# Moving the first two permutation spreads from the vector engine to the scalar engine, with a new semaphore, and issuing scores ahead of the value product on the tensor engine

A Trainium2 kernel in raw Bass, reviewed for correctness before it was run.

## The reference

~~~python
import numpy as np
import jax
import jax.numpy as jnp
def _softmax(x, axis=-1):
    return jax.nn.softmax(x, axis=axis)
def _gelu(x):
    return jax.nn.gelu(x, approximate=True)
def _silu(x):
    return jax.nn.silu(x)
def _sigmoid(x):
    return jax.nn.sigmoid(x)
def _layernorm(x, axis=-1, eps=1e-05):
    m = jnp.mean(x, axis=axis, keepdims=True)
    v = jnp.var(x, axis=axis, keepdims=True)
    return (x - m) / jnp.sqrt(v + eps)
def _scatter_add(tgt, idx, src, axis=0):
    return tgt.at[idx].add(src)
def _segment_sum(src, seg, n):
    return jax.ops.segment_sum(src, seg, n)
kernel_name = 'mk_flamingo_gated_d1_seqx_r4_7d5304'
def setup_inputs(seed: int=0):
    np.random.seed(seed)
    _w = jnp.asarray
    def _rec_inputs():
        import jax
        import jax.numpy as jnp
        _rk = jax.random.key(seed)
        x = -0.0002928 + 1 * jax.random.normal(jax.random.fold_in(_rk, 1), (16, 128, 256), jnp.float32)
        _lenS = 128 - jax.random.randint(jax.random.fold_in(_rk, 7), (16,), 0, max(1, 128 // 4) + 1, jnp.int32)
        _lenS2 = 128 - jax.random.randint(jax.random.fold_in(_rk, 8), (16,), 0, max(1, 128 // 4) + 1, jnp.int32)
        _ctx_1024P = jax.random.normal(jax.random.fold_in(_rk, 11), (16, 16, 256), jnp.float32)
        _ctx_1024c = jax.random.dirichlet(jax.random.fold_in(_rk, 511), 0.3 * jnp.ones((16,), jnp.float32), (16, 128))
        _ctx_1024t = jnp.einsum('bsk,bkd->bsd', _ctx_1024c, _ctx_1024P)
        _ctx_1024t = _ctx_1024t * jax.lax.rsqrt(jnp.mean(jnp.square(_ctx_1024t)) + 1e-12) * 0.953939
        ctx_1024 = -1.39393e-06 + 0.999914 * (_ctx_1024t + 0.3 * jax.random.normal(jax.random.fold_in(_rk, 611), (16, 128, 256), jnp.float32))
        _g = jax.random.normal(jax.random.fold_in(_rk, 9001), (2, 1), jnp.float32)
        _g = jnp.sign(_g) * jnp.maximum(jnp.abs(_g), 1.0) + (_g == 0) * 1.0
        g_xattn = _g[0]
        g_ffn = _g[1]
        return (x, ctx_1024, g_xattn, g_ffn)
    x, ctx_1024, g_xattn, g_ffn = _rec_inputs()
    def _L0_xattn_setup():
        import jax, jax.numpy as jnp
        import numpy as np
        NUM_HEADS = 16
        key = jax.random.key(seed)
        ks = jax.random.split(key, 8)
        B, S, E = (2, 512, 256)
        std = 0.02
        return {'q': jax.random.normal(ks[0], (B, S, E), dtype=jnp.float32), 'k': jax.random.normal(ks[1], (B, S, E), dtype=jnp.float32), 'v': jax.random.normal(ks[2], (B, S, E), dtype=jnp.float32), 'Wq': jax.random.normal(ks[3], (E, E), dtype=jnp.float32) * std, 'Wk': jax.random.normal(ks[4], (E, E), dtype=jnp.float32) * std, 'Wv': jax.random.normal(ks[5], (E, E), dtype=jnp.float32) * std, 'Wo': jax.random.normal(ks[6], (E, E), dtype=jnp.float32) * std, 'bo': jnp.zeros((E,), dtype=jnp.float32)}
    _L0_xattn_all = _L0_xattn_setup()
    _L0_xattn_in = {k: v for k, v in _L0_xattn_all.items() if k in ('Wq', 'Wk', 'Wv', 'Wo', 'bo')}
    del _L0_xattn_all
    def _L0_ffn_setup():
        import jax, jax.numpy as jnp
        import numpy as np
        DM = 256
        NEXPERTS = 32
        EXPERTSETS = 4
        EXPERTSIZE = 32
        BATCH, SEQ = (4, 512)
        key = jax.random.key(seed)
        k0, k1, k2, k3 = jax.random.split(key, 4)
        scale = 0.02
        x = jax.random.normal(k0, (BATCH, SEQ, DM), jnp.float32)
        controller = jax.random.normal(k1, (DM, NEXPERTS, EXPERTSETS), jnp.float32) * scale
        f1 = jax.random.normal(k2, (DM, NEXPERTS, EXPERTSETS, EXPERTSIZE), jnp.float32) * scale
        bias = jnp.zeros((NEXPERTS, EXPERTSETS, EXPERTSIZE), jnp.float32)
        f2 = jax.random.normal(k3, (NEXPERTS, EXPERTSETS, EXPERTSIZE, DM), jnp.float32) * scale
        return {'x': x, 'controller': controller, 'f1': f1, 'bias': bias, 'f2': f2}
    _L0_ffn_all = _L0_ffn_setup()
    _L0_ffn_in = {k: v for k, v in _L0_ffn_all.items() if k in ('controller', 'f1', 'bias', 'f2')}
    del _L0_ffn_all
    return {'x': x, 'ctx_1024': ctx_1024, 'g_xattn': g_xattn, 'g_ffn': g_ffn, 'L0_xattn_Wq': _L0_xattn_in['Wq'], 'L0_xattn_Wk': _L0_xattn_in['Wk'], 'L0_xattn_Wv': _L0_xattn_in['Wv'], 'L0_xattn_Wo': _L0_xattn_in['Wo'], 'L0_xattn_bo': _L0_xattn_in['bo'], 'L0_ffn_controller': _L0_ffn_in['controller'], 'L0_ffn_f1': _L0_ffn_in['f1'], 'L0_ffn_bias': _L0_ffn_in['bias'], 'L0_ffn_f2': _L0_ffn_in['f2']}
def reference(x, ctx_1024, g_xattn, g_ffn, L0_xattn_Wq, L0_xattn_Wk, L0_xattn_Wv, L0_xattn_Wo, L0_xattn_bo, L0_ffn_controller, L0_ffn_f1, L0_ffn_bias, L0_ffn_f2):
    import jax
    import jax.numpy as jnp
    def _L0_xattn_ref(q, k, v, Wq, Wk, Wv, Wo, bo):
        import jax, jax.numpy as jnp
        import numpy as np
        NUM_HEADS = 16
        B, S, E = q.shape
        H = NUM_HEADS
        D = E // H
        Q = (q @ Wq.T).reshape(B, S, H, D).transpose(0, 2, 1, 3)
        K = (k @ Wk.T).reshape(B, S, H, D).transpose(0, 2, 1, 3)
        V = (v @ Wv.T).reshape(B, S, H, D).transpose(0, 2, 1, 3)
        scores = jnp.einsum('bhsd,bhtd->bhst', Q, K)
        causal = jnp.tril(jnp.ones((S, S), dtype=bool))
        scores = jnp.where(causal, scores, -jnp.inf)
        scores = scores / np.sqrt(D).astype(np.float32)
        attn = jax.nn.softmax(scores, axis=-1)
        out = jnp.einsum('bhst,bhtd->bhsd', attn, V)
        out = out.transpose(0, 2, 1, 3).reshape(B, S, E)
        return out @ Wo.T + bo
    def _L0_ffn_ref(x, controller, f1, bias, f2):
        import jax, jax.numpy as jnp
        import numpy as np
        DM = 256
        NEXPERTS = 32
        EXPERTSETS = 4
        EXPERTSIZE = 32
        BATCH, SEQ = (4, 512)
        B, L, d = x.shape
        t = controller.shape[1]
        g = L // t
        grouped = x.reshape(B, g, t, d)
        logits = jnp.einsum('bgtd,des->bgtes', grouped, controller)
        tie = jnp.linspace(0.0, 1e-06, t, dtype=logits.dtype).reshape(t, 1, 1)
        logits = logits + tie
        perm = (logits == jnp.max(logits, axis=-3, keepdims=True)).astype(x.dtype)
        perm = jax.lax.stop_gradient(perm)
        dispatched = jnp.einsum('bgtd,bgtes->bgesd', grouped, perm)
        inner = jax.nn.relu(jnp.einsum('bgesd,desf->bgesf', dispatched, f1) + bias)
        intermediate = jnp.einsum('bgesf,esfd->bgesd', inner, f2)
        out = jnp.einsum('bgesd,bgtes->bgtd', intermediate, perm)
        return out.reshape(B, L, d)
    x = x + jnp.tanh(g_xattn[0]) * _L0_xattn_ref(_layernorm(x, axis=-1), ctx_1024, ctx_1024, L0_xattn_Wq, L0_xattn_Wk, L0_xattn_Wv, L0_xattn_Wo, L0_xattn_bo)
    x = x + jnp.tanh(g_ffn[0]) * _L0_ffn_ref(_layernorm(x, axis=-1), L0_ffn_controller, L0_ffn_f1, L0_ffn_bias, L0_ffn_f2)
    return x
_drawn_inputs = setup_inputs
def setup_inputs(seed=0):
    import zlib
    import numpy as np
    out = dict(_drawn_inputs(seed))
    spreads = {'L0_xattn_bo': (0.0, 0.1), 'L0_ffn_bias': (0.0, 0.553)}
    factors = {'L0_xattn_Wq': 8.0, 'L0_xattn_Wk': 8.0}
    for name, (base, spread) in spreads.items():
        noise = np.random.default_rng([zlib.crc32(name.encode()), seed]).standard_normal(out[name].shape)
        drawn = base * np.exp(spread * noise) if base else spread * noise
        out[name] = jnp.asarray(drawn.astype(out[name].dtype))
    for name, factor in factors.items():
        out[name] = (out[name] * factor).astype(out[name].dtype)
    return out
~~~

## The kernel before

This version passed the check below.

Parts that the change does not touch are left out, as marked.

~~~python
from contextlib import ExitStack
import concourse.bass as bass
from concourse import mybir
F32 = mybir.dt.float32
F32R = mybir.dt.float32r
I32 = mybir.dt.int32
BF16 = mybir.dt.bfloat16
ALU = mybir.AluOpType
ACT = mybir.ActivationFunctionType
AX_X = mybir.AxisListType.X
P = 128
NB = 16
E = 256
KH = E // P
H = 16
D = E // H
HC = 4
NC = H // HC
DP = 32
VP = 3 * D
NE, NS, F = 32, 4, 32
SLOTS = NE * NS
T = 32
NG = P // T
GROUPS = NB * NG
HR = 4
NG2 = NB // 2
CH = NB * NC
LT = 8
LA = 10
SLOTS_N = 4 * NB + 17
PARTS = 3
XL = ((0, 2), (2, 4), (4, 8), (8, 12), (12, 16))
TERMS = 6
SROWS = TERMS * D
TROWS = SROWS + PARTS
COPIES = TERMS * 16
STACKS = 4
CR = 4
VR = 3
PR = 4
PAIRS = NE // 2
HALF = P // 2
BIAS_SETS = 4
SENT = (0, 1, 3, 4, 6, 7, 9, 10)
KEPT = tuple(p for p in range(PAIRS) if p not in SENT)
EXPERTS = tuple(e for p in range(PAIRS) for e in
                ((SENT.index(p) // 2 + 4 * (SENT.index(p) % 2), SENT.index(p) // 2 + 4 * (SENT.index(p) % 2) + 8) if p in SENT
                 else (PAIRS + 2 * KEPT.index(p), PAIRS + 2 * KEPT.index(p) + 1)))
YR = 4
OVER = 4 * KH * E * 2 + (1 + 2 * 3) * KH * P - 4 * P
G2 = GROUPS // 2
YK = NB // 2 * 2 * E
SHUT = -3.0e38
RSTD_STAGES = 13
EPS = 1e-5
RSQRT_SEED = float(0x5F3759DF)
NEG = -(2.0 ** 100)
def build(nc, x, ctxT, wattn, gbo, ctrl, wexp, constf, out):
    with ExitStack() as ctx, ExitStack() as early, ExitStack() as routing:
        def sb(name, shape, dt=F32):
            return ctx.enter_context(nc.sbuf_tensor(name, shape, dt))
        def sb_att(name, shape, dt=F32):
            return early.enter_context(nc.sbuf_tensor(name, shape, dt))
        def sem(name):
            return ctx.enter_context(nc.semaphore(name))
        banks = ctx.enter_context(nc.psum_tensor("banks", [P, 8, 512], F32))
# ... lines 68 to 93 left out
        hb = sb("hb", [P, HR, 2 * GROUPS])
        parity = sb("parity", [P, 2])
        shut = sb("shut", [P, 2])
        bm = sb("bm", [P, 2, NE])
# ... lines 98 to 124 left out
        permb = routing.enter_context(nc.sbuf_tensor("permb", [P, 2, 2, 2, HALF], F32R))
        routing.enter_context(nc.sbuf_tensor("over_others", [P, OVER], F32))
        rh = routing.enter_context(nc.sbuf_tensor("rh", [P, 4, E], F32R))
        rl = routing.enter_context(nc.sbuf_tensor("rl", [P, 4, E], F32R))
# ... lines 129 to 144 left out
        y_rows = nc.dram_tensor("y_rows", (HALF, GROUPS, E), F32).ap()
# ... lines 146 to 187 left out
        v_ready = sem("v_ready")
        s_done = sem("s_done")
        max_ready = sem("max_ready")
        mask_placed = sem("mask_placed")
        np_step = sem("np_step")
        np_ready = sem("np_ready")
        nT_done = sem("nT_done")
        nT_ready = sem("nT_ready")
        rows_loaded = [sem(f"rows_loaded{i}") for i in range(2)]
        t_done = sem("t_done")
        p_ready = sem("p_ready")
        pz_ready = sem("pz_ready")
        av_done = sem("av_done")
        rsum_ready = sem("rsum_ready")
        on_ready = sem("on_ready")
        onh_ready = sem("onh_ready")
        onl_ready = sem("onl_ready")
        y_done = sem("y_done")
        xb_ready = sem("xb_ready")
        x1_ready = sem("x1_ready")
        rn_ready = sem("rn_ready")
        rh_ready = sem("rh_ready")
        rl_ready = sem("rl_ready")
        rT_done = sem("rT_done")
        rT_ready = sem("rT_ready")
        lg_done = sem("lg_done")
        lt_ready = sem("lt_ready")
        gmax_ready = sem("gmax_ready")
        perm_ready = sem("perm_ready")
        pm_done = sem("pm_done")
        pm_ready = sem("pm_ready")
        d_done = sem("d_done")
        d_kept = sem("d_kept")
        d_kept_dve = sem("d_kept_dve")
        parity_step = sem("parity_step")
        bm_ready = sem("bm_ready")
        h_done = sem("h_done")
        h_ready_act = sem("h_ready_act")
        h_ready_dve = sem("h_ready_dve")
        e_done = sem("e_done")
        y_loaded = [sem(f"y_loaded{i}") for i in range(2)]
        y_sent = [sem(f"y_sent{i}") for i in range(YR)]
        y_kept_act = sem("y_kept_act")
        y_kept_dve = sem("y_kept_dve")
        yT_done = sem("yT_done")
        ys_ready = [sem(f"ys_ready{i}") for i in range(2)]
        c_done = sem("c_done")
        yo_ready = sem("yo_ready")
        BS, BT, BO, BA, BB = bank[0:2], bank[2:4], bank[4:6], bank[6], bank[7]
        K, Q, V, WO = 0, 1, 2, 3
        block = ctx.enter_context(nc.Block())
        @block.sync
        def _(sp):
            def load_x(i):
                lo, hi = XL[i]
                sp.dma_start(xs[:, lo:hi, :], x[lo:hi].rearrange("b s e -> s b e")).then_inc(x_loaded[i], 16)
            def load_context(g):
                if g >= 2:
                    sp.wait_ge(c_ready, g - 1)
                sp.dma_start(cT[:, g % 2], ctxT[2 * g:2 * g + 2].rearrange("b p k t -> p b k t"))\
                    .then_inc(ctx_loaded[g % 2], 16)
            def stack(st, at, g, parts, i, ready, stacked):
                sp.wait_ge(ready, g + 1)
# ... lines 251 to 328 left out
            def send_rows(q):
                p = SENT[q]
                first = EXPERTS[2 * p]
                for t in range(2):
                    if t == 0:
                        sp.wait_ge(y_kept_act, p + 1)
                    else:
                        sp.wait_ge(y_kept_dve, p + 1)
                    for c in range(2):
# ... lines 338 to 369 left out
        def _(pool):
# ... lines 371 to 425 left out
            def rows_high(b):
                pool.wait_ge(rn_ready, b + 1)
                if b >= 4:
                    pool.wait_ge(d_done, b - 3)
                pool.tensor_copy(rh[:, b % 4], xn[:, b % 4]).then_inc(rh_ready, 1)
            pool.wait_ge(ident_loaded, 16)
# ... lines 432 to 439 left out
            for n in range(SLOTS_N):
                s, g = n % 8, n // 8
                if n == 3 or s % 4 == 0 and 1 <= n // 4 - 1 < NB:
                    split_max(n // 4 - 1 if n > 3 else 0)
                if 0 <= n - LT < CH:
                    drop_above(n - LT)
# ... lines 446 to 457 left out
                if n == CH - 8:
                    pool.wait_ge(consts_loaded, 16)
                    pool.tensor_tensor(parity[:, :], groupmask[:, 0:2], groupmask[:, 2:4], ALU.add).then_inc(parity_step, 1)
                    pool.wait_ge(parity_step, 1)
                    pool.tensor_scalar(shut[:, :], parity[:, :], -1.0, -SHUT, ALU.add, ALU.mult).then_inc(parity_step, 1)
                    pool.wait_ge(small_loaded, 16)
                    for k in range(2):
# ... lines 465 to 478 left out
            def biases(q):
# ... lines 480 to 482 left out
                for c in range(2):
                    last = pool.tensor_scalar(bm[:, c, q * n:(q + 1) * n], wx[:, q * n:(q + 1) * n, KH * P + E],
                                              parity[:, c:c + 1], shut[:, c:c + 1], ALU.mult, ALU.add)
                last.then_inc(bm_ready, 1)
            pool.wait_ge(parity_step, 2)
            for q in range(BIAS_SETS):
                biases(q)
        @block.tensor
        def _(pe):
# ... lines 492 to 506 left out
            def project_k(g, o, to):
                if o == 0:
                    pe.wait_ge(c_ready, g + 1)
                project(to, K, cTh[:, g % CR], cTl[:, g % CR], o, k_done if o == KH - 1 else None)
            def project_q(g, o, to):
                if o == 0:
                    pe.wait_ge(xTh_ready, g + 1)
                    pe.wait_ge(xTl_ready, g + 1)
                project(to, Q, xTh, xTl, o, q_done if o == KH - 1 else None)
            def project_rows(to, high, low, m, done):
                parts = [(src[:, i, :], wt[:, m, i, :])
# ... lines 518 to 535 left out
            def heads(n):
                o, e = (n % NC) // 2, n % 2
                return n // NC, [(4 * e + j) * 2 + o for j in range(HC)]
            def scores(n):
                b, idx = heads(n)
                g = b // 2
# ... lines 542 to 545 left out
                if n < 2:
                    pe.matmul(to[:, :], identb, causal, start=True, stop=False, skip_group_check=True)
                else:
                    pe.wait_ge(mask_placed, n - 1)
                for j, h in enumerate(idx):
# ... lines 551 to 574 left out
            def weigh_v(n):
                b, (o, e) = n // NC, ((n % NC) // 2, n % 2)
                if n % NC == 0:
                    pe.wait_ge(v_ready, b + 1)
                    if b >= 2:
                        pe.wait_ge(on_ready, b - 1)
                pe.wait_ge(pz_ready, n + 1)
                window = slice(D * (1 - e), D * (1 - e) + DP)
                for at, kind in ((0, "v"), (E, "ones")):
                    for j in range(HC):
                        left = va[:, b % VR, o * 8 + 4 * e + j, window] if kind == "v" else ones[:, window]
                        last = pe.matmul(BO[b % 2][j * DP:(j + 1) * DP, at + o * P:at + (o + 1) * P], left,
                                         pT[:, n % PR, j * P:(j + 1) * P], start=(e == 0 and at == 0), stop=(e == 1),
                                         tile_position=(0, j * DP), skip_group_check=True)
                last.then_inc(av_done, 1)
            BR, BL, BP = bank[0], bank[1], (bank[2], bank[7])
            BD = ((bank[3], bank[6]), (bank[4], bank[5]))
            def transpose_r(b):
                pe.wait_ge(rn_ready, b + 1)
                for h in range(KH):
                    last = pe.transpose(BR[:, h * P:(h + 1) * P], xn[:, b % 4, h * P:(h + 1) * P], ident)
                last.then_inc(rT_done, 1)
            def logits(b):
                pe.wait_ge(rT_ready, b + 1)
                if b >= 1:
                    pe.wait_ge(lt_ready, b)
                for h in range(KH):
                    last = pe.matmul(BL[:, 0:P], ctrl_sb[:, h, :], rT[:, h, :], start=(h == 0), stop=(h == KH - 1))
                last.then_inc(lg_done, 1)
            def spread(b):
                pe.wait_ge(perm_ready, b + 1)
                if b >= 2:
                    pe.wait_ge(pm_ready, b - 1)
                pe.transpose(BP[b % 2][:, 0:P], permT[:, b, :], ident).then_inc(pm_done, 1)
            def gather(b):
                k = b % 2
                pe.wait_ge(pm_ready, b + 1)
                pe.wait_ge(rl_ready, b + 1)
                if b >= 2:
                    pe.wait_ge(d_kept, b - 1)
                for h in range(KH):
                    for q, part in enumerate((rh, rl)):
                        for t in range(2):
                            rows = slice(t * HALF, (t + 1) * HALF)
                            last = pe.matmul(BD[k][t][:, h * E:(h + 1) * E], part[rows, b % 4, h * P:(h + 1) * P],
                                             permb[rows, k].rearrange("p d g s -> p (d g s)"),
                                             start=(q == 0), stop=(q == 1), tile_position=(t * HALF, 0),
                                             skip_group_check=True)
                last.then_inc(d_done, 1)
            pe.wait_ge(ident_loaded, 16)
            transpose_x(0, BB)
            pe.wait_ge(w_low[K], 1)
            for o in range(KH):
                project_k(0, o, BA)
            pe.wait_ge(w_low[Q], 1)
            for o in range(KH):
                project_q(0, o, bank[4])
            for o in range(KH):
                project_k(1, o, bank[5])
            transpose_x(1, bank[3])
            pe.wait_ge(kr_ready, 1)
            for o in range(KH):
                project_k(2, o, BA)
            pe.wait_ge(masks_ready, 3)
            pe.wait_ge(ones_ready, 2)
            pe.wait_ge(shift_stacked, 16)
            for n in range(SLOTS_N):
                s, g = n % 8, n // 8
                if 0 <= n - LT < CH:
                    if n == LT:
                        pe.wait_ge(qr_ready, 2)
                    scores_less_max(n - LT)
                if 0 <= n - LA < CH:
                    weigh_v(n - LA)
                if n < CH:
                    scores(n)
                if s % 4 == 1 and 0 <= n // 4 - 1 < NB:
                    if n == 5:
                        pe.wait_ge(xTl_ready, 1)
                    spread_max(n // 4 - 1)
                if s == 0 and 1 <= g < NG2 - 2:
                    project_k(g + 2, 1, BA)
                if s % 4 == 2 and 0 <= n // 4 - 1 < NB:
                    project_v(n // 4 - 1)
                if s == 2 and g + 2 < NG2:
                    pe.wait_ge(kr_ready, g + 3)
                    transpose_x(g + 2, BA)
                if n < KH:
                    project_q(1, n, bank[2])
                if s in (4, 5) and g + 2 < NG2:
                    project_q(g + 2, s - 4, BA)
                if s % 4 == 3 and 0 <= (n - 19) // 4 < NB:
                    project_out((n - 19) // 4)
                if s == 7 and g + 3 < NG2:
                    pe.wait_ge(qr_ready, g + 3)
                    project_k(g + 3, 0, BA)
                if n == CH + 2:
                    pe.wait_ge(max_ready, CH)
                    pe.wait_ge(ctrl_ready, 1)
                    transpose_r(0)
                if n in (CH + 4, CH + 6):
                    logits((n - CH - 4) // 2)
                    transpose_r((n - CH - 2) // 2)
                if n == CH + 10:
                    pe.wait_ge(p_ready, CH)
                    spread(0)
                if n == CH + 12:
                    logits(2)
                    transpose_r(3)
                    gather(0)
            pe.wait_ge(x1_ready, NB)
            spread(1)
            def route(b):
                if b + 2 < NB:
# ... lines 689 to 691 left out
                if b + 1 < NB:
                    spread(b + 1)
                gather(b)
            for b in range(1, NB):
                route(b)
            def expert_in(e):
                kind, at = int(EXPERTS[e] < PAIRS), EXPERTS[e] % PAIRS
                pe.wait_ge(wx_loaded[e], 16)
                if e >= HR:
                    if e % 2 == 0:
                        pe.wait_ge(h_ready_act, (e - HR) // 2 + 1)
                    else:
                        pe.wait_ge(h_ready_dve, (e - HR) // 2 + 1)
                for h in range(KH):
# ... lines 706 to 712 left out
            def expert_out(p):
# ... lines 714 to 718 left out
                if p in SENT:
                    for e in (2 * p, 2 * p + 1):
                        for t in range(2):
                            f = slice(t * HALF, (t + 1) * HALF)
                            last = pe.matmul(bank[4 + 2 * (p % 2) + t][:, (e % 2) * E:(e % 2 + 1) * E],
                                             hb[f, e % HR, :],
                                             wx[f, e, KH * P:KH * P + E], start=True, stop=True,
                                             tile_position=(t * HALF, 0), skip_group_check=True)
                else:
                    for e in (2 * p, 2 * p + 1):
                        for h in range(KH):
# ... lines 730 to 745 left out
            BC = bank[0:2]
            def kept(b):
                if b % 4 == 1:
                    pe.wait_ge(ys_ready[1], b // 4 + 1)
                else:
                    pe.wait_ge(ys_ready[0], b - (b + 2) // 4 + 1)
            def transpose_y(b):
# ... lines 753 to 782 left out
        def _(act):
# ... lines 784 to 788 left out
            def context_high(g):
                act.wait_ge(ctx_loaded[g % 2], 16 * (g // 2 + 1))
                if g >= CR:
                    act.wait_ge(v_done, 2 * (g - CR + 1))
                act.activation(cTh[:, g % CR], cT[:, g % 2], ACT.Copy).then_inc(c_high, 1)
            def by_dim(t, m):
                return t[:, m].rearrange("p k (o h d) -> p (k o) d h", o=KH, d=D)
            def weight_high(m):
                act.wait_ge(w_loaded[m], 16)
                if m in (K, Q):
                    for j in range(2 * KH):
                        last = act.activation(wh[:, m].rearrange("p k (o d h) -> p (k o) d h", o=KH, d=D)[:, j],
                                              by_dim(w, m)[:, j], ACT.Copy)
                else:
                    last = act.activation(wh[:, m], w[:, m], ACT.Copy)
                last.then_inc(w_high, 1)
            def high_part(parts, i, of, g, done, stacked, ready):
                act.wait_ge(done, g + 1)
                if g >= 2:
                    act.wait_ge(stacked[(g - 2) % STACKS], COPIES * ((g - 2) // STACKS + 1))
                act.activation(parts[:, g % 2, i, :], of, ACT.Copy).then_inc(ready, 1)
            def mid_part(parts, rest, g, rest_ready, ready):
                act.wait_ge(rest_ready, g + 1)
                act.activation(parts[:, g % 2, 1, :], rest[:, :], ACT.Copy).then_inc(ready, 1)
            def k_high(g, of=BA):
                high_part(kp, 2, of, g, k_done, k_stacked, kh_ready)
# ... lines 815 to 820 left out
            def xT_high(g, of=BA):
                act.wait_ge(xT_done, g + 1)
                if g >= 1:
                    act.wait_ge(q_done, g)
                act.activation(xTh[:, :, :, :], of.rearrange("p (b k t) -> p b k t", b=2, k=KH), ACT.Copy)\
                    .then_inc(xTh_ready, 1)
            def keep_v(b):
# ... lines 828 to 830 left out
                if b >= VR:
                    act.wait_ge(av_done, NC * (b - VR + 1))
                act.activation(va[:, b % VR, :, D:2 * D], BB[:, 0:E].rearrange("p (h d) -> p h d", h=H), ACT.Copy)\
                    .then_inc(v_ready, 1)
            def exps(n):
                act.wait_ge(t_done, n + 1)
                if n >= PR:
                    act.wait_ge(av_done, n - PR + 1)
                act.activation(pT[:, n % PR, :], BT[n % 2], ACT.Exp, scale=float(D) ** -0.5).then_inc(p_ready, 1)
            def place_mask(n):
                act.wait_ge(max_ready, n - 1)
                act.activation(BS[n % 2], causal, ACT.Copy).then_inc(mask_placed, 1)
            def keep_max(b):
                act.wait_ge(nT_done, b + 1)
                if b >= 2:
                    act.wait_ge(rows_loaded[b % 2], 16 * (b // 2))
                act.activation(nT[:, b % 2, :], BB[0:PARTS * H, 0:P], ACT.Copy).then_inc(nT_ready, 1)
            def out_high(b):
                act.wait_ge(on_ready, b + 1)
                if b >= 2:
                    act.wait_ge(y_done, b - 1)
                act.activation(onh[:, b % 2], on[:, b % 2], ACT.Copy).then_inc(onh_ready, 1)
            def rows_high(b):
                act.wait_ge(rn_ready, b + 1)
                act.activation(rh[:, b % 4], xn[:, b % 4], ACT.Copy).then_inc(rh_ready, 1)
            def keep_r(b):
                act.wait_ge(rT_done, b + 1)
                act.activation(rT[:, :, :], bank[0][:, 0:E].rearrange("p (h t) -> p h t", h=KH), ACT.Copy)\
                    .then_inc(rT_ready, 1)
            def place_max(b):
                act.wait_ge(nT_ready, b + 1)
                act.dma_start(qst[SROWS:TROWS, (b // 2) % STACKS, :, b % 2, :], nT[:, b % 2, :])\
                    .then_inc(rows_loaded[b % 2], 16)
            weight_high(K)
            context_high(0)
            weight_high(Q)
            context_high(1)
            xT_high(0, BB)
            weight_high(V)
            k_high(0)
            context_high(2)
            k_mid(0)
            q_high(0, bank[4])
            q_mid(0)
            k_high(1, bank[5])
            act.wait_ge(gates_loaded, 16)
            act.activation(tg[:, :], gates_sb[:, :], ACT.Tanh).then_inc(tanh_ready, 1)
            k_mid(1)
            xT_high(1, bank[3])
            for n in range(SLOTS_N):
                s, g = n % 8, n // 8
                if 1 <= n < CH - 1:
                    place_mask(n + 1)
                if s == 3 and g + 2 < NG2:
                    xT_high(g + 2)
                if s % 4 == 3 and 0 <= n // 4 - 1 < NB:
                    keep_v(n // 4 - 1)
                if s % 4 == 3 and 0 <= n // 4 - 3 < NB:
                    out_high(n // 4 - 3)
                if 0 <= n - LT < CH:
                    exps(n - LT)
                if s % 4 == 1 and 0 <= n // 4 - 1 < NB:
                    keep_max(n // 4 - 1)
                    if n // 4 - 1 < 2:
                        place_max(n // 4 - 1)
                if s == 1 and g + 2 < NG2:
                    k_high(g + 2)
                if n == 2:
                    q_high(1, bank[2])
                if s == 2 and g + 2 < NG2:
                    k_mid(g + 2)
                if n == 3:
                    q_mid(1)
                if n == 15:
                    weight_high(WO)
                if s == 4 and g + 3 < NG2:
                    context_high(g + 3)
                if s == 6 and g + 2 < NG2:
                    q_high(g + 2)
                if s == 7 and g + 2 < NG2:
                    q_mid(g + 2)
                if CH - 1 <= n < CH + 2:
                    rows_high(n - CH + 1)
                if n in (CH + 2, CH + 4, CH + 6):
                    keep_r((n - CH - 2) // 2)
            def keep_d(b, halves=2):
                act.wait_ge(d_done, b + 1)
                for t in range(halves):
                    last = act.activation(by_group(t, b), by_column(bank[((3, 6), (4, 5))[b % 2][t]]), ACT.Copy)
                last.then_inc(d_kept, 1)
            for b in range(NB):
                if b + 3 < NB:
                    keep_r(b + 3)
                keep_d(b, 2 if b < NB - 2 else 1)
            def hidden(e):
                act.wait_ge(h_done, e + 1)
                if e >= HR:
                    act.wait_ge(e_done, (e - HR) // 2 + 1)
                if e % (NE // BIAS_SETS) == 0:
                    act.wait_ge(bm_ready, e // (NE // BIAS_SETS) + 1)
                for c in range(2):
                    last = act.activation(by_copy(hb, e, c), columns(e, c), ACT.Relu, bias=bm[:, c, e:e + 1])
                last.then_inc(h_ready_act, 1)
            def keep_y(p):
                act.wait_ge(e_done, p + 1)
                if p in SENT:
                    q = SENT.index(p)
                    if q >= YR:
                        act.wait_ge(y_sent[q % YR], 4 * 16 * (q // YR))
                    act.activation(sent[q % YR][0], bank[4 + 2 * (p % 2)], ACT.Copy).then_inc(y_kept_act, 1)
                else:
                    at = KEPT.index(p) * 2 * G2
                    act.activation(by_set[:, 0, :, :, at:at + 2 * G2],
                                   bank[4 + 2 * (p % 2)].rearrange("p (h c x) -> p h c x", h=KH, c=4), ACT.Copy)\
                        .then_inc(y_kept_act, 1)
            hidden(0)
            for p in range(PAIRS):
                if p < PAIRS - 1:
                    hidden(2 * p + 2)
                keep_y(p)
            for b in range(NB):
                if b % 4 != 1:
                    act.wait_ge(yT_done, b + 1)
                    for k in range(2):
                        at = k * YK + b % (NB // 2) * 2 * E
                        last = act.activation((y0, yw)[b // (NB // 2)][0:HALF, at:at + 2 * E],
                                              bank[2 + b % 6][k * HALF:(k + 1) * HALF], ACT.Copy)
                    last.then_inc(ys_ready[0], 1)
        @block.vector
        def _(dve):
# ... lines 961 to 966 left out
            def rstd(stage, lo, hi):
# ... lines 968 to 970 left out
                if stage == 0:
                    dve.tensor_tensor(m, stats[:, lo:hi, 1], stats[:, lo:hi, 4], ALU.add)
                    dve.tensor_tensor(q, stats[:, lo:hi, 1], stats[:, lo:hi, 4], ALU.subtract)
                    step(dve.tensor_tensor(v, stats[:, lo:hi, 2], stats[:, lo:hi, 5], ALU.add), lo)
                elif stage == 1:
                    dve.tensor_scalar(m, m, 0.5, None, ALU.mult)
                    dve.tensor_scalar(v, v, 1.0 / E, EPS, ALU.mult, ALU.add)
                    step(dve.tensor_tensor(q, q, q, ALU.mult), lo)
                elif stage == 2:
                    step(dve.scalar_tensor_tensor(v, q, 0.25, v, ALU.mult, ALU.add), lo)
                elif stage == 3:
                    dve.tensor_scalar(y.bitcast(I32), v.bitcast(I32), -0.5, RSQRT_SEED, ALU.mult, ALU.add)
                    step(dve.tensor_scalar(q, v, -0.5, None, ALU.mult), lo)
                elif stage % 3 == 1:
                    step(dve.tensor_tensor(t, q, y, ALU.mult), lo)
                elif stage % 3 == 2:
                    step(dve.tensor_tensor(t, t, y, ALU.mult), lo)
                else:
                    step(dve.scalar_tensor_tensor(y, t, 1.5, y, ALU.add, ALU.mult), lo)
            def rstd_ready(lo):
# ... lines 991 to 1038 left out
                dve.wait_ge(av_done, NC * (b + 1))
                dve.reciprocal(rsum[:, :, :], BO[b % 2][:, E:2 * E].rearrange("p (h t) -> p h t", h=KH))\
                    .then_inc(rsum_ready, 1)
                dve.wait_ge(rsum_ready, b + 1)
                if b >= 2:
                    dve.wait_ge(onl_ready, b - 1)
                dve.tensor_tensor(on[:, b % 2], BO[b % 2][:, 0:E].rearrange("p (h t) -> p h t", h=KH), rsum[:, :, :],
                                  ALU.mult).then_inc(on_ready, 1)
            def residual(b):
                dve.wait_ge(y_done, b + 1)
                dve.wait_ge(xb_ready, b + 1)
                dve.scalar_tensor_tensor(xs[:, b, :], BB[:, 0:E], tg[:, 0:1], xs[:, b, :], ALU.mult, ALU.add)\
                    .then_inc(x1_ready, 1)
                dve.wait_ge(x1_ready, b + 1)
                dve.bn_stats(stats[:, b, :], xs[:, b, :]).then_inc(stats_ready, 1)
            def tied(b):
                return bank[6][:, b * P:(b + 1) * P] if b < 2 else bank[(2, 7)[b % 2]][:, P:2 * P]
            def add_ramp(b):
                dve.wait_ge(lg_done, b + 1)
                dve.tensor_tensor(tied(b), bank[1][:, 0:P], tie, ALU.add).then_inc(lt_ready, 1)
            def pick(b):
                lg = tied(b).rearrange("p (g t) -> p g t", g=NG)
                if b > 0:
                    dve.wait_ge(perm_ready, b)
                dve.wait_ge(lt_ready, b + 1)
                dve.tensor_reduce(gmax[:, :], lg, AX_X, ALU.max).then_inc(gmax_ready, 1)
                dve.wait_ge(gmax_ready, b + 1)
                dve.tensor_tensor(permT[:, b, :].rearrange("p (g t) -> p g t", g=NG), lg,
                                  gmax[:, :, None].to_broadcast([P, NG, T]), ALU.is_equal).then_inc(perm_ready, 1)
            def spread(b):
                dve.wait_ge(pm_done, b + 1)
                if b >= 2:
                    dve.wait_ge(d_done, b - 1)
                if b == 0:
                    dve.wait_ge(parity_step, 1)
                dve.tensor_tensor(permb[:, b % 2],
                                  bank[(2, 7)[b % 2]][:, 0:P].rearrange("p (d s) -> p d s", d=2)[:, :, None, :]
                                  .to_broadcast([P, 2, 2, HALF]),
                                  parity[:, None, :, None].to_broadcast([P, 2, 2, HALF]), ALU.mult).then_inc(pm_ready, 1)
            def stages(lo, hi, first, end):
                for stage in range(first, min(end, RSTD_STAGES)):
                    rstd(stage, lo, hi)
            statistics(0, 2, 0)
            stages(0, 2, 0, RSTD_STAGES)
            rstd_ready(0)
            normalize_x(0)
            normalize_x(1)
            weight_low(Q)
            statistics(2, 4, 2)
            xT_low(0, BB)
            statistics(4, 8, 2)
            k_rest(0)
            stages(2, 8, 0, 8)
            q_rest(0, bank[4])
            stages(2, 8, 8, 10)
            q_low_first()
            stages(2, 8, 10, RSTD_STAGES)
            rstd_ready(2)
            normalize_x(2)
            normalize_x(3)
            k_rest(1, bank[5])
            xT_low(1, bank[3])
            dve.wait_ge(gates_loaded, 16)
            dve.wait_ge(tanh_ready, 1)
            dve.tensor_scalar(bo_sb[:, :], bo_sb[:, :], tg[:, 0:1], None, ALU.mult).then_inc(bo_ready, 1)
            late = 8
            for n in range(SLOTS_N):
# ... lines 1106 to 1115 left out
                    q_rest(1, bank[2])
                if s == 3 and g + 2 < NG2:
                    xT_low(g + 2)
                if s == 6 and g + 2 < NG2:
                    q_rest(g + 2)
                if s % 4 == 2 and 0 <= n // 4 - 3 < NB:
                    weigh_out(n // 4 - 3)
                for lo, first in ((8, 7), (12, 16)):
                    if first <= n < first + 2:
                        statistics(lo + 2 * (n - first), lo + 2 * (n - first) + 2, lo)
                    if first + 2 <= n < first + 9:
                        stages(lo, lo + 4, 2 * (n - first - 2), 2 * (n - first - 2) + 2)
                    if n == first + 8:
                        rstd_ready(lo)
                if n == CH - 15:
                    dve.wait_ge(stats_ready, late)
                if 0 <= n - CH + 15 < RSTD_STAGES:
                    stages(0, late, n - CH + 15, n - CH + 16)
                if n == CH + 1:
                    dve.wait_ge(stats_ready, 12)
                if 0 <= n - CH - 1 < RSTD_STAGES:
                    stages(late, 12, n - CH - 1, n - CH)
                if CH - 2 <= n < CH + 2:
                    if n == CH - 2:
                        rstd_ready(0)
                    normalize(n - CH + 2, rn_ready)
                if n in (CH + 5, CH + 7):
                    if n == CH + 5:
                        dve.wait_ge(consts_loaded, 16)
                    add_ramp((n - CH - 5) // 2)
                    pick((n - CH - 5) // 2)
                if n == CH + 11:
                    spread(0)
                if n == CH + 12:
                    add_ramp(2)
                    dve.wait_ge(rl_ready, 1)
                    normalize(4, rn_ready)
                    pick(2)
            spread(1)
            dve.wait_ge(stats_ready, NB)
            def route(b):
                if b + 4 in (late, 12):
                    rstd_ready(b + 4)
                stages(12, NB, 2 * (b - 1), 2 * b - 1)
                if b + 2 < NB:
                    add_ramp(b + 2)
                if b + 4 < NB:
                    dve.wait_ge(rl_ready, b + 1)
                    normalize(b + 4, rn_ready)
                stages(12, NB, 2 * b - 1, 2 * b)
                if b + 2 < NB:
                    pick(b + 2)
                if b + 1 < NB:
                    spread(b + 1)
            for b in range(1, NB):
                route(b)
            for b in range(NB - 2, NB):
                dve.wait_ge(d_done, b + 1)
                dve.tensor_copy(by_group(1, b), by_column(bank[(6, 5)[b % 2]]))\
                    .then_inc(d_kept_dve, 1)
            def hidden(e):
                dve.wait_ge(h_done, e + 1)
                if e >= HR:
                    dve.wait_ge(e_done, (e - HR) // 2 + 1)
                if e % (NE // BIAS_SETS) == 1:
                    dve.wait_ge(bm_ready, e // (NE // BIAS_SETS) + 1)
                for c in range(2):
                    last = dve.tensor_scalar(by_copy(hb, e, c), columns(e, c), bm[:, c, e:e + 1], 0.0, ALU.add, ALU.max)
                last.then_inc(h_ready_dve, 1)
            def keep_y(p):
                dve.wait_ge(e_done, p + 1)
                if p in SENT:
# ... lines 1188 to 1190 left out
                    dve.tensor_copy(sent[q % YR][1], bank[5 + 2 * (p % 2)]).then_inc(y_kept_dve, 1)
                else:
                    at = KEPT.index(p) * 2 * G2
                    dve.tensor_copy(by_set[:, 1, :, :, at:at + 2 * G2],
# ... lines 1195 to 1215 left out
def constants():
# ... lines 1217 to 1221 left out
    ramp = np.broadcast_to(np.tile(step, NG)[None, :], (P, P))
# ... lines 1223 to 1225 left out
def kernel(**inputs):
# ... lines 1227 to 1247 left out
    for name, v in laid.items():
        v = _np.ascontiguousarray(v)
        arrays[f"in_{name}_dram"] = v
        args.append(nc.dram_tensor(f"in_{name}_dram", v.shape, _mybir.dt.from_np(v.dtype), kind="ExternalInput").ap())
    args.append(nc.dram_tensor("out_0_dram", (NB, P, E), F32, kind="ExternalOutput").ap())
# ... lines 1253 to 1256 left out
~~~

## The change

The vector engine is busy at the hand-over from attention to routing, so the permutation copies for batches 0 and 1 go to the scalar engine. Each becomes two Copy activations scaled per partition by `parity`. A separate semaphore `pm_ready_act` counts these two, and `pm_ready` counts only batches 2 to 15. In the attention loop the tensor engine issues `scores(n)` before `weigh_v(n - LA)`, so the max chain starts earlier in each slot.

~~~diff
--- before.py
+++ after.py
@@ -215,8 +215,9 @@
         gmax_ready = sem("gmax_ready")
         perm_ready = sem("perm_ready")
         pm_done = sem("pm_done")
         pm_ready = sem("pm_ready")
+        pm_ready_act = sem("pm_ready_act")
         d_done = sem("d_done")
         d_kept = sem("d_kept")
         d_kept_dve = sem("d_kept_dve")
         parity_step = sem("parity_step")
@@ -602,14 +603,19 @@
                     last = pe.matmul(BL[:, 0:P], ctrl_sb[:, h, :], rT[:, h, :], start=(h == 0), stop=(h == KH - 1))
                 last.then_inc(lg_done, 1)
             def spread(b):
                 pe.wait_ge(perm_ready, b + 1)
-                if b >= 2:
-                    pe.wait_ge(pm_ready, b - 1)
+                if b >= 4:
+                    pe.wait_ge(pm_ready, b - 3)
+                elif b >= 2:
+                    pe.wait_ge(pm_ready_act, b - 1)
                 pe.transpose(BP[b % 2][:, 0:P], permT[:, b, :], ident).then_inc(pm_done, 1)
             def gather(b):
                 k = b % 2
-                pe.wait_ge(pm_ready, b + 1)
+                if b < 2:
+                    pe.wait_ge(pm_ready_act, b + 1)
+                else:
+                    pe.wait_ge(pm_ready, b - 1)
                 pe.wait_ge(rl_ready, b + 1)
                 if b >= 2:
                     pe.wait_ge(d_kept, b - 1)
                 for h in range(KH):
@@ -643,12 +649,12 @@
                 if 0 <= n - LT < CH:
                     if n == LT:
                         pe.wait_ge(qr_ready, 2)
                     scores_less_max(n - LT)
+                if n < CH:
+                    scores(n)
                 if 0 <= n - LA < CH:
                     weigh_v(n - LA)
-                if n < CH:
-                    scores(n)
                 if s % 4 == 1 and 0 <= n // 4 - 1 < NB:
                     if n == 5:
                         pe.wait_ge(xTl_ready, 1)
                     spread_max(n // 4 - 1)
@@ -860,8 +866,16 @@
             def place_max(b):
                 act.wait_ge(nT_ready, b + 1)
                 act.dma_start(qst[SROWS:TROWS, (b // 2) % STACKS, :, b % 2, :], nT[:, b % 2, :])\
                     .then_inc(rows_loaded[b % 2], 16)
+            def spread(b):
+                act.wait_ge(pm_done, b + 1)
+                if b == 0:
+                    act.wait_ge(parity_step, 1)
+                for g in range(2):
+                    last = act.activation(permb[:, b, :, g, :], bank[(2, 7)[b]][:, 0:P].rearrange("p (d s) -> p d s", d=2),
+                                          ACT.Copy, scale=parity[:, g:g + 1])
+                last.then_inc(pm_ready_act, 1)
             weight_high(K)
             context_high(0)
             weight_high(Q)
             context_high(1)
@@ -912,8 +926,10 @@
                 if CH - 1 <= n < CH + 2:
                     rows_high(n - CH + 1)
                 if n in (CH + 2, CH + 4, CH + 6):
                     keep_r((n - CH - 2) // 2)
+                if n == CH + 10:
+                    spread(0)
             def keep_d(b, halves=2):
                 act.wait_ge(d_done, b + 1)
                 for t in range(halves):
                     last = act.activation(by_group(t, b), by_column(bank[((3, 6), (4, 5))[b % 2][t]]), ACT.Copy)
@@ -921,8 +937,10 @@
             for b in range(NB):
                 if b + 3 < NB:
                     keep_r(b + 3)
                 keep_d(b, 2 if b < NB - 2 else 1)
+                if b == 0:
+                    spread(1)
             def hidden(e):
                 act.wait_ge(h_done, e + 1)
                 if e >= HR:
                     act.wait_ge(e_done, (e - HR) // 2 + 1)
@@ -1066,12 +1084,9 @@
                 dve.tensor_tensor(permT[:, b, :].rearrange("p (g t) -> p g t", g=NG), lg,
                                   gmax[:, :, None].to_broadcast([P, NG, T]), ALU.is_equal).then_inc(perm_ready, 1)
             def spread(b):
                 dve.wait_ge(pm_done, b + 1)
-                if b >= 2:
-                    dve.wait_ge(d_done, b - 1)
-                if b == 0:
-                    dve.wait_ge(parity_step, 1)
+                dve.wait_ge(d_done, b - 1)
                 dve.tensor_tensor(permb[:, b % 2],
                                   bank[(2, 7)[b % 2]][:, 0:P].rearrange("p (d s) -> p d s", d=2)[:, :, None, :]
                                   .to_broadcast([P, 2, 2, HALF]),
                                   parity[:, None, :, None].to_broadcast([P, 2, 2, HALF]), ALU.mult).then_inc(pm_ready, 1)
@@ -1143,16 +1158,13 @@
                     if n == CH + 5:
                         dve.wait_ge(consts_loaded, 16)
                     add_ramp((n - CH - 5) // 2)
                     pick((n - CH - 5) // 2)
-                if n == CH + 11:
-                    spread(0)
                 if n == CH + 12:
                     add_ramp(2)
                     dve.wait_ge(rl_ready, 1)
                     normalize(4, rn_ready)
                     pick(2)
-            spread(1)
             dve.wait_ge(stats_ready, NB)
             def route(b):
                 if b + 4 in (late, 12):
                     rstd_ready(b + 4)
~~~

## The check

The check is the build for the chip, then a run in the instruction-level simulator with its race detector on. The run must end, and the outputs must be finite and agree with the reference within bounds. The ways it can end:

A. it passes
B. a data race: two accesses to the same memory (SBUF, PSUM or DRAM) that nothing orders, a PSUM bank conflict among them
C. a semaphore race: a wait that different increments can meet, or an increment or clear that is not ordered with a wait and can change what the wait sees
D. deadlock or hang: instructions wait on each other for ever, whether the build finds the cycle, the simulator stops, or the run times out
E. NaN or inf turns up in an output or on the way
F. wrong values: finite, but they differ from the reference by more than the check allows
G. a read of memory that was never written or still holds another tile's data, or an access out of bounds
H. the build refuses the kernel: no space, an operand or instruction that the hardware rules do not allow, or a check of the builder such as low-precision accumulation
I. the chip stops the program with an error

## The review, before the run

**PSUM banks 2 and 7 (highest risk).** `BP` puts the transposed permutation in columns 0:128 of bank 2 (even b) or bank 7 (odd b). From b = 2 on, `tied(b)` puts the ramped logits in columns 128:256 of the same banks. Before the change the vector engine did both the spread read and the `add_ramp`/`pick` accesses, so the rule on two engines in one bank did not apply to them. Now the scalar engine reads `bank[(2, 7)[b]][:, 0:P]` for b = 0, 1 while the vector engine writes `tied(2)` and `tied(3)`.

- b = 1: the tensor engine issues `spread(1)` (pm_done = 2), then `route(1)`, whose elided lines must contain `logits(3)` (lg_done = 4). `logits(3)` needs only `rT_ready` 4 and `lt_ready` 3. `rT_ready` 4 comes from `keep_r(3)`, which precedes `keep_d(0)` and `spread(1)` on the scalar engine. `add_ramp(3)` waits only for `lg_done` 4. Nothing makes it wait for `pm_ready_act` 2.
- Timing: two scalar reads of 128 columns with a pointer scale take roughly 0.5 to 0.7 µs. Two small fp32 matmuls take about as long or less, so the write to bank 7 can land during the second read.
- b = 0: `add_ramp(2)` at CH+12 waits for `lg_done` 3. The tensor engine issues `logits(2)` before `gather(0)`, the first instruction to wait for `pm_ready_act` 1. This pair is also unordered, though `project_out(14)` between them makes a time overlap less likely.

The columns are disjoint, but the Trainium skill's PSUM page says two engines in the same bank and quadrant collide whatever the columns. In `keep_d` and `keep_y` the kernel keeps the two engines' halves in separate banks: `keep_d` uses banks 6/5 for the vector half, and `keep_y` uses 4+ against 5+.

**Bank 6, `gather(0)` against `pick(1)`.** The old `pm_ready` wait ordered these. The new wait does not, since `spread(0)` follows only `pick(0)`. `project_out(14)` at n = 75 must follow `residual(13)`, which reads BB. With SLOTS_N = 81, `residual` evidently runs at n = 4b+20 = 72, after `pick(1)` at 71. That closes it, through elided lines.

**permb.** The scalar engine writes slots 0 and 1. `gather(0)` and `gather(1)` wait for `pm_ready_act` 1 and 2. Vector `spread(b)` waits for `d_done` b-1 before overwriting, so this is ordered. `permb` also overlays early attention storage. The size of OVER suggests the first 512 columns are `wh[:, K]`, last read near n = 40. If `rsum` came first, `weigh_out(15)` at n = 74 would race as well.

**Counts.** Vector `spread(b)` leaves `pm_ready` = b-1. `gather(b >= 2)` waits for b-1, and tensor `spread(b >= 4)` waits for b-3, meaning spread(b-2) is done. For b = 2, 3 the wait is `pm_ready_act` 1, 2. All match. The final `pm_ready` is 14, and no visible wait wants 16.

**parity.** The scalar engine waits for `parity_step` 1. The vector engine inherits that through `d_done`, so this is safe.

**Deadlock.** Scalar `spread(0)` at n = 74 needs tensor slot 74, which needs `p_ready` 64 from scalar slot 71. `spread(1)` follows `keep_d(0)`, which needs only `gather(0)`. No cycle.

**scores before weigh_v.** `scores(n)` needs `mask_placed` n-1, which depends on the maximum of n-2. `weigh_out` on the vector engine waits for a `weigh_v` from the previous tensor slot, while the needed maxima come earlier. No cycle. The two use different banks.

**Values, shapes and dtypes.** `permb[:, b, :, g, :]` and its source are both [128, 2, 64]. The 0/1 products are exact, and scalar copies into F32R already exist. A pointer scale on Copy is the only build question.

Least trust: scalar `spread(1)` reading bank 7 beside vector `add_ramp(3)`. A pass would need the detector to ignore disjoint columns of one bank, or the timing to miss.

A 0.29, B 0.59, C 0.02, D 0.04, E 0.01, F 0.02, G 0.01, H 0.02, I 0.00

Forecast: B.

## The result

The version failed with a data race.

~~~text
PsumBankConflict: PSUM bank conflict (core 0): DVE WRITE(banks) and the earlier Activation READ(banks) both use PSUM bank 2, partitions 0-31, and nothing orders them: the earlier instruction is Activation instruction #246 and engine DVE is only synchronized with Activation instructions through #244. Two engines may not access one 2048-byte PSUM bank within the same 32-partition quadrant at the same time, reads included and whether or not their bytes overlap (here partitions 0-127 on Activation and 0-127 on DVE): the bank is one single-ported RAM per partition and the hardware does not arbitrate. On trn2 the NEFF runs to completion and NRT reports TRAINIUM_NC_ERROR_TYPE_PSUM_COLLISION (NRT_EXEC_COMPLETED_WITH_ERR, code 1004), a colliding read can return corrupted data and a colliding Activation or DVE write is mostly dropped; measured for every pairing of a PE write, an Activation read or write and a DVE read or write in one block, clean across quadrants and across banks. Order the two with a semaphore wait, or put them on different banks. (neuron-cc's scheduler fences such pairs, in a pass concourse does not run; Tile serializes the accesses to each PSUM bank.)
Prior Instruction I-4318 : ACT Activation out=[dt.float32r@permb_set+64:[[512, 128], [128, 2], [1, 64]]] in=[dt.float32@banks_set+1024:[[4096, 128], [1, 128]], 0, dt.float32@parity_set+1:[[2, 128], [1, 1]], 0] func=ActivationFunctionType.Copy  update:S[pm_ready_act]++1
Current Instruction I-5153 : DVE TensorTensor wait:S[lg_done]>=3 out=[dt.float32@banks_set+1152:[[4096, 128], [1, 128]]] in=[dt.float32@banks_set+512:[[4096, 128], [1, 128]], dt.float32@cf_set+132:[[296, 128], [1, 128]]] op=AluOpType.add  update:S[lt_ready]++1
~~~

## The repair

A later version passed the same check. Against the failing version:

~~~diff
--- before.py
+++ after.py
@@ -1066,18 +1066,20 @@
                 dve.wait_ge(y_done, b + 1)
                 dve.wait_ge(xb_ready, b + 1)
                 dve.scalar_tensor_tensor(xs[:, b, :], BB[:, 0:E], tg[:, 0:1], xs[:, b, :], ALU.mult, ALU.add)\
                     .then_inc(x1_ready, 1)
                 dve.wait_ge(x1_ready, b + 1)
                 dve.bn_stats(stats[:, b, :], xs[:, b, :]).then_inc(stats_ready, 1)
             def tied(b):
                 return bank[6][:, b * P:(b + 1) * P] if b < 2 else bank[(2, 7)[b % 2]][:, P:2 * P]
             def add_ramp(b):
+                if b in (2, 3):
+                    dve.wait_ge(pm_ready_act, b - 1)
                 dve.wait_ge(lg_done, b + 1)
                 dve.tensor_tensor(tied(b), bank[1][:, 0:P], tie, ALU.add).then_inc(lt_ready, 1)
             def pick(b):
                 lg = tied(b).rearrange("p (g t) -> p g t", g=NG)
                 if b > 0:
                     dve.wait_ge(perm_ready, b)
                 dve.wait_ge(lt_ready, b + 1)
                 dve.tensor_reduce(gmax[:, :], lg, AX_X, ALU.max).then_inc(gmax_ready, 1)
                 dve.wait_ge(gmax_ready, b + 1)
~~~

## Why

**The fault.** Before the change, the vector engine did three things in its own order: `spread(0)` at `n == CH + 11`, then `add_ramp(2)` and `pick(2)` at `n == CH + 12`. The spread reads columns 0:128 of bank 2. `tied(2)` is `bank[(2, 7)[b % 2]][:, P:2 * P]`, columns 128:256 of the same bank. One engine made both accesses and their columns are disjoint, so no semaphore was needed.

The change gives the read to the scalar engine and leaves the write on the vector engine. `add_ramp(b)` still waits only on `dve.wait_ge(lg_done, b + 1)`.

**How the message comes about.** The offsets identify both instructions. The prior one reads `banks_set+1024` (bank 2, column 0), writes `permb_set+64` (b = 0, d = 0, g = 1), takes `parity_set+1` as scale and updates `pm_ready_act`. It is the second activation of scalar `spread(0)`. The current one waits for `lg_done` 3 and writes `banks_set+1152` (bank 2, column 128) from bank 1. It is `add_ramp(2)`.

On the tensor engine, trip 74 runs `pe.wait_ge(p_ready, CH)` and `spread(0)`. Trip 76 runs `logits(2)`, which raises `lg_done` to 3, and only then `gather(0)`, its first wait on `pm_ready_act`. So `lg_done` 3 carries knowledge of the scalar engine as far as `exps(63)` (scalar trip 71), not of `spread(0)` (trip 74).

Between `exps(63)` and the reported activation, the printed scalar code holds only the g = 0 activation. With waits not numbered, #244 is `exps(63)`, #245 is g = 0 and #246 is g = 1. This fits "only synchronized with Activation instructions through #244". The scalar signal after that of `spread(0)` itself comes from `out_high(15)`; the tensor engine should need it first at `project_out(15)` in trip 79, whose waits are left out.

**The repair.** `if b in (2, 3): dve.wait_ge(pm_ready_act, b - 1)` makes `add_ramp(2)` wait for count 1 and `add_ramp(3)` for count 2. The increment sits on `last`, the second of the two reads, so both reads are finished before the write. `pick` follows on the same engine and is covered too. From b = 4 on, both the spread that used the bank and the ramp run on the vector engine again, so no wait is needed.

This is a cure: it adds a real edge between the two engines. It closes no cycle, as the passing run shows. For the first wait, `spread(0)` needs `pm_done` 1, hence `perm_ready` 1 from `pick(0)`, which the vector engine runs in trip 69, before trip 76.

**Not involved.** The order of `scores(n)` and `weigh_v`, the new tensor-engine waits on `pm_ready` and `pm_ready_act`, the dropped `parity_step` wait and the scaled Copy into `permb` all stay as they were. The version that passed keeps them.

**Not settled.** The report names only the b = 0 pair on bank 2. The code leaves `spread(1)` against `add_ramp(3)` on bank 7 equally unordered, provided the left-out lines of the tensor engine's `route` issue `logits(3)` without a further wait. No run shows a version with only one of the two waits. Nor is it shown whether the two instructions overlapped in simulated time.

## On a chip

It could do harm if the two accesses meet in time: the Trainium skill's PSUM page says that a ScalarE read and a VectorE write in one bank and quadrant raise a collision error even on disjoint columns, that the read mostly returns wrong data, and that a write colliding only with a read landed intact, although the tool message calls colliding writes mostly dropped. Here the wrong read would damage `permb`. No run on a chip is shown, and the work the tensor engine does between the two may keep them apart on many runs.

## The review in hindsight

The forecast was right, and the mechanism named is the one reported. The deciding step was to ask which accesses to the same bank the vector engine had made itself before the move, and then to trace `lg_done` back: "`add_ramp(3)` waits only for `lg_done` 4. Nothing makes it wait for `pm_ready_act` 2."

There is one real flaw, in the ranking. The review put least trust in `spread(1)` beside `add_ramp(3)` on bank 7 and set the b = 0 pair lower because `project_out(14)` "makes a time overlap less likely". It also left "the timing to miss" as a way to pass. The report speaks of missing order, not of overlap: "nothing orders them". Read that way, the b = 0 pair comes first in program order, and it is the one reported. The review had already called it "also unordered", so the estimates in µs added nothing.

The review had closed the bank 6 question itself, and its doubt about the storage under `permb` did not come true: the repaired version passed without touching either.

## What to carry to other kernels

When an instruction moves from one engine to another, list every access by the old engine to the same bytes (where one of the two is a write) or to the same PSUM bank and quadrant, including those in other columns. For each one, find the semaphore wait that now orders the pair. A wait on a third engine counts only if that engine had waited, directly or through other engines, for the earlier access of the pair before it signalled. Judge by order and not by estimated time, since the check reported a pair that nothing ordered.
